# A change to a kernel

A Trainium2 kernel in raw Bass. Each change is traced through the code before it is run; then its result is given, and at the end why.

## The reference

~~~python
import numpy as np
import jax
import jax.numpy as jnp
def _softmax(x, axis=-1):
    return jax.nn.softmax(x, axis=axis)
def _gelu(x):
    return jax.nn.gelu(x, approximate=True)
def _silu(x):
    return jax.nn.silu(x)
def _sigmoid(x):
    return jax.nn.sigmoid(x)
def _layernorm(x, axis=-1, eps=1e-05):
    m = jnp.mean(x, axis=axis, keepdims=True)
    v = jnp.var(x, axis=axis, keepdims=True)
    return (x - m) / jnp.sqrt(v + eps)
def _scatter_add(tgt, idx, src, axis=0):
    return tgt.at[idx].add(src)
def _segment_sum(src, seg, n):
    return jax.ops.segment_sum(src, seg, n)
kernel_name = 'mk_macaron_d1_jaxref_r8_cd50b3'
def setup_inputs(seed: int=0):
    np.random.seed(seed)
    _w = jnp.asarray
    def _L0_attn_setup():
        import jax, jax.numpy as jnp
        import numpy as np
        B, S, D = (4, 256, 128)
        def _wkv(k, v, time_decay, u):
            w = -jnp.exp(time_decay)
            b, s, d = k.shape
            aa = jnp.zeros((b, d), k.dtype)
            bb = jnp.zeros((b, d), k.dtype)
            pp = jnp.full((b, d), -1e+30, k.dtype)
            def step(carry, kv):
                aa, bb, pp = carry
                kk, vv = kv
                ww = u + kk
                p = jnp.maximum(pp, ww)
                e1 = jnp.exp(pp - p)
                e2 = jnp.exp(ww - p)
                out = (e1 * aa + e2 * vv) / (e1 * bb + e2)
                ww2 = w + pp
                p2 = jnp.maximum(ww2, kk)
                e1b = jnp.exp(ww2 - p2)
                e2b = jnp.exp(kk - p2)
                return ((e1b * aa + e2b * vv, e1b * bb + e2b, p2), out)
            _, outs = jax.lax.scan(step, (aa, bb, pp), (k.transpose(1, 0, 2), v.transpose(1, 0, 2)))
            return outs.transpose(1, 0, 2)
        key = jax.random.key(seed)
        ks = jax.random.split(key, 10)
        s = 0.02
        return {'x': jax.random.normal(ks[0], (B, S, D), jnp.float32), 'time_mix_k': jax.random.uniform(ks[1], (1, 1, D), jnp.float32), 'time_mix_v': jax.random.uniform(ks[2], (1, 1, D), jnp.float32), 'time_mix_r': jax.random.uniform(ks[3], (1, 1, D), jnp.float32), 'time_decay': jax.random.normal(ks[4], (D,), jnp.float32) * 0.1, 'time_first': jax.random.normal(ks[5], (D,), jnp.float32) * 0.1, 'Wk': jax.random.normal(ks[6], (D, D), jnp.float32) * s, 'Wv': jax.random.normal(ks[7], (D, D), jnp.float32) * s, 'Wr': jax.random.normal(ks[8], (D, D), jnp.float32) * s, 'Wo': jax.random.normal(ks[9], (D, D), jnp.float32) * s}
    _L0_attn_in = _L0_attn_setup()
    def _L0_ffn_setup():
        import jax, jax.numpy as jnp
        import numpy as np
        TOP_K = 2
        key = jax.random.key(seed)
        ks = jax.random.split(key, 5)
        B, T, D, F, E = (4, 256, 128, 512, 8)
        s = 0.02
        return {'x': jax.random.normal(ks[0], (B, T, D), jnp.float32), 'gate_w': jax.random.normal(ks[1], (D, E), jnp.float32) * s, 'w1': jax.random.normal(ks[2], (E, D, F), jnp.float32) * s, 'w3': jax.random.normal(ks[3], (E, D, F), jnp.float32) * s, 'w2': jax.random.normal(ks[4], (E, F, D), jnp.float32) * s}
    _L0_ffn_in = _L0_ffn_setup()
    _d = {'L0_attn_x': _L0_attn_in['x'], 'L0_attn_time_mix_k': _L0_attn_in['time_mix_k'], 'L0_attn_time_mix_v': _L0_attn_in['time_mix_v'], 'L0_attn_time_mix_r': _L0_attn_in['time_mix_r'], 'L0_attn_time_decay': _L0_attn_in['time_decay'], 'L0_attn_time_first': _L0_attn_in['time_first'], 'L0_attn_Wk': _L0_attn_in['Wk'], 'L0_attn_Wv': _L0_attn_in['Wv'], 'L0_attn_Wr': _L0_attn_in['Wr'], 'L0_attn_Wo': _L0_attn_in['Wo'], 'L0_ffn_gate_w': _L0_ffn_in['gate_w'], 'L0_ffn_w1': _L0_ffn_in['w1'], 'L0_ffn_w3': _L0_ffn_in['w3'], 'L0_ffn_w2': _L0_ffn_in['w2']}
    _x0 = _d['L0_attn_x']
    _d['L0_attn_x'] = jax.random.normal(jax.random.fold_in(jax.random.key(seed), 1), (8, 512, 128), dtype=_x0.dtype)
    del _x0
    return _d
def reference(L0_attn_x, L0_attn_time_mix_k, L0_attn_time_mix_v, L0_attn_time_mix_r, L0_attn_time_decay, L0_attn_time_first, L0_attn_Wk, L0_attn_Wv, L0_attn_Wr, L0_attn_Wo, L0_ffn_gate_w, L0_ffn_w1, L0_ffn_w3, L0_ffn_w2):
    def _L0_attn_ref(x, time_mix_k, time_mix_v, time_mix_r, time_decay, time_first, Wk, Wv, Wr, Wo):
        import jax, jax.numpy as jnp
        import numpy as np
        B, S, D = (4, 256, 128)
        def _wkv(k, v, time_decay, u):
            w = -jnp.exp(time_decay)
            b, s, d = k.shape
            aa = jnp.zeros((b, d), k.dtype)
            bb = jnp.zeros((b, d), k.dtype)
            pp = jnp.full((b, d), -1e+30, k.dtype)
            def step(carry, kv):
                aa, bb, pp = carry
                kk, vv = kv
                ww = u + kk
                p = jnp.maximum(pp, ww)
                e1 = jnp.exp(pp - p)
                e2 = jnp.exp(ww - p)
                out = (e1 * aa + e2 * vv) / (e1 * bb + e2)
                ww2 = w + pp
                p2 = jnp.maximum(ww2, kk)
                e1b = jnp.exp(ww2 - p2)
                e2b = jnp.exp(kk - p2)
                return ((e1b * aa + e2b * vv, e1b * bb + e2b, p2), out)
            _, outs = jax.lax.scan(step, (aa, bb, pp), (k.transpose(1, 0, 2), v.transpose(1, 0, 2)))
            return outs.transpose(1, 0, 2)
        shifted = jnp.concatenate([jnp.zeros_like(x[:, :1, :]), x[:, :-1, :]], axis=1)
        xk = x * time_mix_k + shifted * (1.0 - time_mix_k)
        xv = x * time_mix_v + shifted * (1.0 - time_mix_v)
        xr = x * time_mix_r + shifted * (1.0 - time_mix_r)
        k = jnp.einsum('bsd,ed->bse', xk, Wk)
        v = jnp.einsum('bsd,ed->bse', xv, Wv)
        r = jax.nn.sigmoid(jnp.einsum('bsd,ed->bse', xr, Wr))
        wkv = _wkv(k, v, time_decay, time_first)
        out = jnp.einsum('bsd,ed->bse', r * wkv, Wo)
        return out
    def _L0_ffn_ref(x, gate_w, w1, w3, w2):
        import jax, jax.numpy as jnp
        import numpy as np
        TOP_K = 2
        logits = jnp.einsum('btd,de->bte', x, gate_w)
        probs = jax.nn.softmax(logits, axis=-1)
        expert_weights, expert_indices = jax.lax.top_k(probs, TOP_K)
        expert_weights = expert_weights / expert_weights.sum(-1, keepdims=True)
        E = w1.shape[0]
        out = jnp.zeros_like(x)
        for i in range(E):
            wi = jnp.where(expert_indices == i, expert_weights, 0.0).sum(-1)
            h = jax.nn.silu(jnp.einsum('btd,df->btf', x, w1[i])) * jnp.einsum('btd,df->btf', x, w3[i])
            out = out + jnp.einsum('btf,fd->btd', h, w2[i]) * wi[..., None]
        return out
    x = L0_attn_x
    x = x + 0.5 * _L0_ffn_ref(_layernorm(x, axis=-1), L0_ffn_gate_w, L0_ffn_w1, L0_ffn_w3, L0_ffn_w2)
    x = x + _L0_attn_ref(_layernorm(x, axis=-1), L0_attn_time_mix_k, L0_attn_time_mix_v, L0_attn_time_mix_r, L0_attn_time_decay, L0_attn_time_first, L0_attn_Wk, L0_attn_Wv, L0_attn_Wr, L0_attn_Wo)
    x = x + 0.5 * _L0_ffn_ref(_layernorm(x, axis=-1), L0_ffn_gate_w, L0_ffn_w1, L0_ffn_w3, L0_ffn_w2)
    return x
_drawn_inputs = setup_inputs
def setup_inputs(seed=0):
    import zlib
    import numpy as np
    out = dict(_drawn_inputs(seed))
    spreads = {}
    factors = {'L0_attn_time_mix_k': 8.0,
     'L0_attn_time_mix_v': 8.0,
     'L0_attn_time_mix_r': 8.0,
     'L0_attn_time_decay': 8.0,
     'L0_attn_time_first': 8.0,
     'L0_attn_Wk': 8.0,
     'L0_attn_Wv': 4.048,
     'L0_attn_Wr': 8.0,
     'L0_attn_Wo': 4.162,
     'L0_ffn_gate_w': 7.76,
     'L0_ffn_w1': 6.832,
     'L0_ffn_w3': 6.801,
     'L0_ffn_w2': 6.792}
    for name, (base, spread) in spreads.items():
        noise = np.random.default_rng([zlib.crc32(name.encode()), seed]).standard_normal(out[name].shape)
        drawn = base * np.exp(spread * noise) if base else spread * noise
        out[name] = jnp.asarray(drawn.astype(out[name].dtype))
    for name, factor in factors.items():
        out[name] = (out[name] * factor).astype(out[name].dtype)
    return out
~~~

## The kernel

This version passes the check below. Parts that the changes do not touch are left out, as marked.

~~~python
from collections import Counter, namedtuple
from contextlib import ExitStack
import concourse.bass as bass
from concourse import mybir
ALU = mybir.AluOpType
ACT = mybir.ActivationFunctionType
AX = mybir.AxisListType
F32 = mybir.dt.float32
F16 = mybir.dt.float16
BF16 = mybir.dt.bfloat16
I32 = mybir.dt.int32
U8 = mybir.dt.uint8
P = 128
B, S, D = 8, 512, 128
E, F, TOPK = 8, 512, 2
FC = F // P
JU = S // P
FIRST = (1, 2, 3, 2)
SECOND = (3, 3, 2)
UNITS = FIRST + SECOND
R1 = len(FIRST)
RUNS = len(UNITS)
SET = tuple(r % R1 for r in range(RUNS))
SETS = max(SET) + 1
U0 = tuple(sum(UNITS[r // R1 * R1:r]) for r in range(RUNS))
UG = max(UNITS)
JG = UG * JU
T = 128
STEPS = tuple((u * S * TOPK + E * (T - 1)) // T for u in UNITS)
SINGLES = E + 1
PAIRS = tuple((n - SINGLES) // 2 for n in STEPS)
NQ = tuple(n + SINGLES for n in PAIRS)
ROWS = tuple(max(STEPS[g::R1]) * T for g in range(SETS))
START = tuple(sum(STEPS[:r]) for r in range(RUNS + 1))
QSTART = tuple(sum(NQ[:r]) for r in range(RUNS + 1))
TILES = START[RUNS]
assert all(n == 2 * p + SINGLES for n, p in zip(STEPS, PAIRS)) and len(SECOND) <= R1
UPW, DNW = 4 * F // 2, FC * D
WORDS = UPW + DNW
EPS = 1e-5
WS = 64.0
MAGIC = 0x5F3759DF
NEG = -1e30
# ... lines 44 to 69 stand in the diff
        "act": {"norm": 1.9, "mnorm": 1.9, "hi": 0.6, "hi_m": 0.6, "xnT": 0.6, "keep": 0.2, "xT": 1.0, "k": 0.6,
                "v": 0.6, "r": 0.6, "exps": 1.9, "exps2": 2.3, "count": 0.2}}
ROOM = {"dve": 2.1, "act": 1.8}
RATE = 1.6
EARLY = -1
LEAD = 2
Chain = namedtuple("Chain", "steps run unit start follows done")
def make_plan():
    chains = []
    def chain(steps, run, b, first, follows=()):
        chains.append(Chain(steps, run, b, first, list(follows), []))
        return chains[-1]
    def route(run, normed):
        chain(CHOOSE, run, 0, 0, normed)
    mixed = {}
    gathered = {}
    route(1, [chain(TURNED, 1, b, 0) for b in range(UNITS[1])])
    for run in range(2, R1):
        route(run, [chain(NORM, run, b, 0) for b in range(UNITS[run])])
    for g in range(R1):
        for b in range(UNITS[g]):
            mixed[U0[g] + b] = gathered[g, b] = chain(MIX, g, b, 10 ** 6)
        for run in range(R1, RUNS):
            if U0[run] + UNITS[run] in range(U0[g] + 1, U0[g] + UNITS[g] + 1):
                route(run, [chain(NORM, run, b, 0, [mixed[U0[run] + b]]) for b in range(UNITS[run])])
    for run in range(R1, RUNS - 1):
        for b in range(UNITS[run]):
            gathered[run, b] = chain(FINISH, run, b, 10 ** 6)
    plan, early, one = [], range(UNITS[0]), range(UNITS[1])
    for b in early:
        plan += [(EARLY, "stats", 0, b)]
    plan += [(EARLY, "split", 0, 0), (EARLY, "rsqrt", 0, 0)]
    plan += [(EARLY, step, 0, b) for b in early for step in ("norm", "hi")]
    plan += [(EARLY, "split", 0, 1)]
    plan += [(EARLY, "lo", 0, b) for b in early]
    for b in early:
        plan += [(EARLY, step, 0, b) for step in ("turn", "xnT", "logits")]
        plan += [(EARLY, "split", 0, 2 + e) for e in range(2) if b == UNITS[0] - 1]
        plan += [(EARLY, "keep", 0, b)]
    plan += [(EARLY, step, 0, 0) for step, _ in CHOOSE]
    plan += [(EARLY, "stats", 1, b) for b in one] + [(EARLY, "split", 0, 4), (EARLY, "rsqrt", 1, 0)]
    plan += [(EARLY, "split", 0, e) for e in range(5, E)]
# ... lines 112 to 119 stand in the diff
    clock, tile, entered = -1, -1, -1
    while tile < TILES - 1 or any(len(c.done) < len(c.steps) for c in chains):
        clock += 1
        if tile < TILES - 1 and not any(tile + 1 > START[run] - LEAD and left[run] for run in left):
            tile += 1
        wanted = set()
        for eng in ROOM:
            load[eng] = max(0, load[eng] - ROOM[eng])
        for run in range(RUNS - 1):
            if tile == START[run + 1] + SKEW != entered:
                for b in range(UNITS[run]):
                    ask(clock + 1, tile + (8 if run < R1 else 60) + b, "gather", run, b)
                    plan.append((tile, "gather", run, b))
        entered = tile
        room = min(room + RATE, 2 * RATE)
        while room >= 1 and any(w[1] <= clock for w in waiting):
            first = min(w for w in waiting if w[1] <= clock)
            _, _, name, run, b, many = first
# ... lines 138 to 145 left out
        for k, (steps, run, b, start, follows, done) in enumerate(chains):
            lane = [c for c in chains[:k] if c.steps is steps]
            while len(done) < len(steps):
                step, at = steps[len(done)]
# ... lines 150 to 160 left out
                if (step == "xT" and any(c.done and len(c.done) < MIX_DONE for c in lane[:-1])
                        or step == "keep" and any(len(c.done) < 2 or c.done[1] >= clock for c in chains
                                                  if c.steps is CHOOSE and c.run < run)
                        or run != 1 and any(step in COST[eng] and load[eng] >= ROOM[eng] for eng in COST)):
# ... lines 165 to 168 left out
                    held[what] = k
                for eng in COST:
                    load[eng] += COST[eng].get(step, 0)
                done.append(clock)
# ... lines 173 to 179 stand in the diff
    order = [p[1:] for p in PLAN if p[1] in steps]
    return order.index(upto) + 1
def run_of(t):
    return max(r for r in range(RUNS) if START[r] <= t)
def tile_of(t):
    run = run_of(t)
    i = t - START[run]
    if i < 2 * PAIRS[run]:
        return QSTART[run] + i // 2, i % 2, 2
    return QSTART[run] + i - PAIRS[run], 0, 1
TILE_OF = [tile_of(t) for t in range(TILES)]
FIRST_STEP = [next(t for t in range(TILES) if TILE_OF[t][0] == q) for q in range(QSTART[RUNS])]
def last_step(q):
    return FIRST_STEP[q] + TILE_OF[FIRST_STEP[q]][2] - 1
def wait(eng, sem, value):
    if not isinstance(value, int) or value > 0:
        eng.wait_ge(sem, value)
def in_order(tile, step, before_tiles=None):
    for _, name, run, b in (p for p in PLAN if p[0] == EARLY):
        step(name, run, b)
    if before_tiles:
        before_tiles()
    for t in range(TILES):
        tile(t)
        for _, name, run, b in (p for p in PLAN if p[0] == t):
            step(name, run, b)
def last_steps(step):
    for _, name, run, b in (p for p in PLAN if p[0] == TILES):
        step(name, run, b)
def macaron_kernel(nc, x, channel_vecs, att_w, gate, w1, w3, w2, out):
    with ExitStack() as ctx:
        def sb(name, shape, dt=F32):
            return ctx.enter_context(nc.sbuf_tensor(name, shape, dt))
        def ps(name, shape, dt=F32):
# ... lines 214 to 220 stand in the diff
        shared = sb("shared", [P, 2 * E * F])
        gate_w = sb("gate_w", [P, E])
        att_raw = sb("att_raw", [P, 4, D])
        qkv_f = sb("qkv_f", [P, 6, D])
        qkv_w = sb("qkv_w", [P, 6, 2, D], F16)
        vecs = sb("vecs", [P, 5])
        omix = sb("omix", [P, 3])
        wdec = sb("wdec", [P, 2])
        wfull = sb("wfull", [P, S])
        ident = sb("ident", [P, P])
# ... lines 231 to 237 stand in the diff
        mv = sb("mv", [P, B, JU, 2])
        var = sb("var", [P, B, JU])
        bits = sb("bits", [P, B, JU], I32)
        rstd = sb("rstd", [P, B, JU])
# ... lines 242 to 248 stand in the diff
        picks = sb("picks", [P, TOPK, JG, E])
        placed = sb("placed", [P, TOPK, JG, E])
        mx = [sb(f"mx{i}", [P, JG]) for i in range(2)]
        kx = sb("kx", [P, JG])
# ... lines 253 to 259 left out
        tcmp = sb("tcmp", [P, max(NQ), E])
        teid = sb("teid", [P, max(NQ)])
        slotf = sb("slotf", [P, TOPK, JG])
        slot = sb("slot", [P, 2, B * JU], I32)
# ... lines 264 to 275 stand in the diff
        tr = sb("tr", [P, 2, S])
        stage_w = shared[:].rearrange("p (a k f) -> p a k f", a=2, k=E)
        used = [0]
        def part(cols):
            used[0] += cols
            return shared[:, used[0] - cols:used[0]]
        pp, aa, bb = (part(S + 1) for _ in range(3))
        dd, mn, e1, kv, num, den, tm, att = (part(S) for _ in range(8))
        mxx, e2 = (part(2 * S).rearrange("p (a s) -> p a s", a=2) for _ in range(2))
        pa = [ps(f"pa{q}", [P, FC * T]) for q in range(2)]
        pb = [ps(f"pb{q}", [P, FC * T]) for q in range(2)]
        pT = ps("pT", [P, 2, 2 * T], F16)
        py = ps("py", [P, D])
        bkA = ps("bkA", [P, S])
        bkB = ps("bkB", [P, S])
        s_x = [sem(f"x_in{g}") for g in range(R1)]
# ... lines 292 to 297 left out
        s_fill = [sem(f"rows_zeroed{g}") for g in range(SETS)]
        s_rest = [sem(f"more_rows_zeroed{g}") for g in range(SETS)]
# ... lines 300 to 312 left out
        s_aread = sem("bankA_read")
        s_bfull = sem("bankB_full")
        s_bread = sem("bankB_read")
        s_chosen = sem("chosen_made")
# ... lines 317 to 322 stand in the diff
        s_rT = sem("tile_copied")
        s_up1 = sem("w1_up_done")
        s_up3 = sem("w3_up_done")
        s_sil = sem("silu_done")
        s_h = sem("h_made")
# ... lines 328 to 341 stand in the diff
        NORMS = ("norm", "mnorm")
        RSQRTS = ("rsqrt", "mrsqrt")
        SPLITS = {"norm": "hi", "mnorm": "hi_m"}
# ... lines 345 to 350 stand in the diff
        def _(sp):
            xv = x.rearrange("b (j p) d -> p (b j) d", p=P)
            ov = out.rearrange("b (j p) d -> p (b j) d", p=P)
            def load_x(g):
                js = slice(U0[g] * JU, (U0[g] + UNITS[g]) * JU)
# ... lines 356 to 362 stand in the diff
            load_x(0)
            sp.dma_start(gate_w[:], gate).then_inc(s_gate, 16)
            sp.dma_start(vecs[:], channel_vecs).then_inc(s_vecs, 16)
            stage(0)
# ... lines 367 to 370 left out
            sp.wait_ge(s_zrow, 1)
            fill(0, 0, STEPS[0] * T, s_fill)
            sp.dma_start(att_raw[:], att_w).then_inc(s_attw, 16)
            for e in range(E):
                sp.dma_start(ffn_w[:, e, UPW:WORDS].rearrange("p (c d) -> p c d", d=D),
                             w2[e, :, :].rearrange("(c p) d -> p c d", p=P)).then_inc(s_w2, 16)
            for g in range(1, R1):
                fill(g, 0, STEPS[g] * T, s_fill)
                if g > 1:
                    load_x(g)
            for g in range(SETS):
                if ROWS[g] > STEPS[g] * T:
                    fill(g, STEPS[g] * T, ROWS[g], s_rest)
            def load(q):
# ... lines 385 to 392 stand in the diff
                             ).then_inc(s_rin[q % SLOTS], 16)
            def store(t):
                run = run_of(t)
                at = (t - START[run]) * T
                sp.wait_ge(s_yrow, t + 1)
                sp.dma_start(rows_out[SET[run]][at:at + T, :], yrow[:, t % YSLOTS, :]
                             ).then_inc(s_yst[t % YSLOTS], 16)
# ... lines 400 to 412 stand in the diff
                    step(name, run, b)
            last_steps(step)
            sp.wait_ge(s_out, 16 * B)
        @block.gpsimd
        def _(pool):
# ... lines 418 to 423 left out
                               pattern=[[-1, P]], channel_multiplier=1).then_inc(s_const, 1)
            pool.wait_ge(s_const, 4)
            pool.tensor_copy(ident16[:], ident[:]).then_inc(s_const, 1)
            pool.iota(e_desc[:], [[0, JG], [-1, E]], E, 0, allow_small_or_imprecise_dtypes=True).then_inc(s_const, 1)
# ... lines 428 to 468 stand in the diff
            act.activation(wdec[:, 0:1], vecs[:, 3:4], ACT.Exp).then_inc(s_wexp, 1)
            def split(e):
                act.wait_ge(s_stage[e], 32)
                act.activation(up_w[:, e, 0::2, :], stage_w[:, :, e, :], ACT.Copy, scale=WS).then_inc(s_uphi, 1)
            def split_mix():
                act.wait_ge(s_qf, 1)
                act.activation(qkv_w[:, :, 0, :], qkv_f[:], ACT.Copy, scale=WS).then_inc(s_qhi, 1)
            def copy_T(q):
                n = TILE_OF[FIRST_STEP[q]][2] * T
                act.wait_ge(s_turn, q + 1)
                if q >= 2:
                    act.wait_ge(s_up3, last_step(q - 2) + 1)
                act.activation(rT[:, q % 2, :, 0:n], pT[:, :, 0:n], ACT.Copy).then_inc(s_rT, 1)
# ... lines 482 to 488 stand in the diff
                act.wait_ge(s_up1, t + 1)
                act.activation(sil[:, t % 2, :], pa[t % 2][:], ACT.Silu, scale=1.0 / WS).then_inc(s_sil, 1)
                if t >= SKEW:
                    copy_y(t - SKEW)
            def normalise(name, run, b):
                u, js = units(run, b)
                i, at = count(NORMS, (name, run, b)), xn_slot(name, run, b)
                scale = "mrsqrt" if name == "mnorm" else "rsqrt"
                act.wait_ge(s_rstd, count(RSQRTS, (scale, run, 0 if (scale, run < 2) == ("rsqrt", True) else b)))
                if i > XSLOTS:
                    order = [p[1:] for p in PLAN if p[1] in NORMS]
                    old, orun, ob = order[i - XSLOTS - 1]
                    act.wait_ge(s_lo, count(("lo", "lo_m"), ("lo" if old == "norm" else "lo_m", orun, ob)))
                    if old == "norm":
                        act.wait_ge(s_afull, count(A_STEPS, ("turn", orun, ob)))
                for j in range(JU):
                    ins = act.activation(xn[:, at, j, :], xres[:, js, :][:, j, :], ACT.Identity,
                                         bias=shift[:, u, j:j + 1], scale=rstd[:, u, j:j + 1])
                ins.then_inc(s_xn, 1)
            def step(name, run, b):
                u, js = units(run, b)
# ... lines 510 to 514 left out
                if name in ("hi", "hi_m"):
                    src = ("norm" if name == "hi" else "mnorm", run, b)
                    act.wait_ge(s_xn, count(NORMS, src))
                    act.activation(parts[:, js, 0:D], xn[:, xn_slot(*src), :, :], ACT.Copy).then_inc(s_hi, 1)
                if name == "xnT":
                    act.wait_ge(s_afull, count(A_STEPS, ("turn", run, b)))
                    wait(act, s_bfull, count(("xnT",), me) and last_logits(run, b))
                    act.activation(xnT[:], bkA[:], ACT.Copy).then_inc(s_aread, 1)
                if name == "keep":
                    act.wait_ge(s_bfull, count(B_STEPS, ("logits", run, b)))
                    wait(act, s_chosen, run)
                    act.activation(logit[:, b * JU:(b + 1) * JU, :],
                                   bkB[:, 0:JU * E].rearrange("p (j e) -> p j e", e=E), ACT.Copy).then_inc(s_bread, 1)
                if name == "count":
                    act.wait_ge(s_chosen, run + 1)
                    jg = JU * UNITS[run]
                    act.activation(ed[:, 0, 0:jg], ed[:, 1, 0:jg], ACT.Tanh, scale=0.5).then_inc(s_ed, 1)
                if name == "xT":
                    act.wait_ge(s_afull, count(A_STEPS, ("turn_m", run, b)))
                    act.activation(xT[:, u % 2, :, 2:S + 2], bkA[:].bitcast(F16).rearrange("p (h s) -> p h s", h=2),
                                   ACT.Copy).then_inc(s_aread, 1)
                if name == "k":
                    act.wait_ge(s_bfull, count(B_STEPS, ("pk", run, b)))
                    wait(act, s_att, count(("att",), ("att", run, b)) - 2)
                    act.activation(kk[:, u % 2, :], bkB[:], ACT.Copy, scale=1.0 / WS).then_inc(s_bread, 1)
                if name == "v":
                    act.wait_ge(s_afull, count(A_STEPS, ("pv", run, b)))
                    act.activation(vv[:, u % 2, :], bkA[:], ACT.Copy, scale=0.5 / WS).then_inc(s_aread, 1)
                if name == "r":
                    act.wait_ge(s_bfull, count(B_STEPS, ("pr", run, b)))
                    act.activation(tr[:, u % 2, :], bkB[:], ACT.Tanh, scale=0.5 / WS).then_inc(s_bread, 1)
                if name == "exps":
                    act.wait_ge(s_min, count(("gaps",), ("gaps", run, b)))
                    wait(act, s_sums, count(("weigh",), ("weigh", run, b)) - 1)
                    act.activation(e1, mn, ACT.Exp)
                if name == "exps2":
                    act.activation(e2[:], mxx[:], ACT.Exp, scale=-1.0).then_inc(s_exp, 1)
# ... lines 552 to 559 left out
        def _(dve):
            chained = [0]
            def link(ins):
                chained[0] += 1
                ins.then_inc(s_chain, 1)
                dve.wait_ge(s_chain, chained[0])
            dve.memset(zrow[:], 0.0).then_inc(s_zrow, 1)
# ... lines 567 to 573 left out
            def statistics(run, b):
                u, js = units(run, b)
                for j in range(JU):
                    ins = dve.bn_stats(stats[:, j, :], xres[:, js, :][:, j, :])
                link(ins)
                for j in range(JU):
                    ins = dve.bn_aggr(mv[:, u, j, :], stats[:, j, :])
                link(ins)
            def rsqrt(bs):
# ... lines 583 to 594 left out
                dve.scalar_tensor_tensor(shift[:, bs, :], mv[:, bs, :, 0], -1.0, r, ALU.mult,
                                         ALU.mult).then_inc(s_rstd, 1)
            def parts_lo(name, run, b):
                u, js = units(run, b)
                src = ("norm" if name == "lo" else "mnorm", run, b)
                dve.wait_ge(s_xn, count(NORMS, src))
                dve.wait_ge(s_hi, count(("hi", "hi_m"), (SPLITS[src[0]], run, b)))
                dve.tensor_tensor(parts[:, js, D:2 * D], xn[:, xn_slot(*src), :, :], parts[:, js, 0:D],
                                  ALU.subtract).then_inc(s_lo, 1)
            def pick_expert(run, c):
                jg = JU * UNITS[run]
# ... lines 606 to 608 left out
                if c == 0:
                    dve.wait_ge(s_const, 7)
                    dve.wait_ge(s_bread, max(count(B_STEPS, ("logits", run, b)) for b in range(UNITS[run])))
# ... lines 612 to 619 left out
                else:
                    wait(dve, s_ed, run)
                    dve.tensor_tensor(ed[:, 1, 0:jg], mx[1][:, 0:jg], mx[0][:, 0:jg], ALU.subtract)
                    dve.tensor_tensor(chosen[:, 0:jg, :], picks[:, 0, 0:jg, :], picks[:, 1, 0:jg, :],
                                      ALU.add).then_inc(s_chosen, 1)
            def place(run):
                pairs, singles, low, base, more = (ne[:, i, :] for i in range(5))
                dve.wait_ge(s_bfull, count(B_STEPS, ("count", run, 0)))
                dve.tensor_scalar(nei[:, 0, :], bkB[:, 0:E], float(T - 1), None, ALU.add).then_inc(s_bread, 1)
# ... lines 629 to 640 left out
            def place2(run):
                jg = JU * UNITS[run]
                js = slice(U0[run] * JU, U0[run] * JU + jg)
                at, inside, both = rt[0][:, 0:jg, :], rt[1][:, 0:jg, :], placed[:, :, 0:jg, :]
# ... lines 645 to 647 left out
                dve.tensor_tensor(at, bkA[:, 0:jg * E].rearrange("p (j e) -> p j e", e=E), each(3),
                                  ALU.add).then_inc(s_aread, 1)
# ... lines 650 to 652 left out
                link(dve.tensor_tensor(at, at, inside, ALU.add))
                link(dve.tensor_tensor(both, picks[:, :, 0:jg, :], at[:, None, :, :].to_broadcast([P, TOPK, jg, E]),
                                       ALU.mult))
                link(dve.tensor_reduce(slotf[:, :, 0:jg], both, AX.X, ALU.add))
                dve.tensor_copy(slot[:, :, js], slotf[:, :, 0:jg]).then_inc(s_slots, 1)
            def tiles(run):
                np, nq = PAIRS[run], NQ[run]
                dve.tensor_tensor(tcmp[:, 0:np, :], t_iota[:, 0:np, :], pc[:, None, 1:].to_broadcast([P, np, E]),
                                  ALU.is_ge)
                link(dve.tensor_tensor(tcmp[:, np:nq, :], t_iota[:, 0:SINGLES, :],
                                       sc[:, None, 1:].to_broadcast([P, SINGLES, E]), ALU.is_ge))
                te = teid[:, 0:nq]
                link(dve.tensor_reduce(te, tcmp[:, 0:nq, :], AX.X, ALU.add))
                dve.tensor_scalar(eid[:, QSTART[run]:QSTART[run + 1]], te, float(E - 1), float(WORDS), ALU.min,
                                  ALU.mult).then_inc(s_eid, 1)
            def expert_weights(run):
                jg = JU * UNITS[run]
# ... lines 670 to 677 stand in the diff
                                         ALU.mult, ALU.subtract).then_inc(s_uplo, 1)
            def weights():
                dve.wait_ge(s_attw, 16)
                dve.wait_ge(s_vecs, 16)
                dve.wait_ge(s_wexp, 1)
                dve.wait_ge(s_uplo, E)
                dve.tensor_scalar(omix[:], vecs[:, 0:3], -1.0, 1.0, ALU.mult, ALU.add)
                link(dve.tensor_scalar(wdec[:, 0:1], wdec[:, 0:1], -1.0, None, ALU.mult))
                dve.tensor_tensor(wdec[:, 1:2], wdec[:, 0:1], vecs[:, 4:5], ALU.add)
                dve.tensor_scalar(wfull[:], wfull[:], wdec[:, 0:1], None, ALU.add)
                for i in range(3):
                    dve.tensor_scalar(qkv_f[:, i, :], att_raw[:, i, :], vecs[:, i:i + 1], None, ALU.mult)
                    ins = dve.tensor_scalar(qkv_f[:, 3 + i, :], att_raw[:, i, :], omix[:, i:i + 1], None, ALU.mult)
                ins.then_inc(s_qf, 1)
# ... lines 692 to 694 left out
            def split_mix():
                dve.wait_ge(s_qf, 1)
                dve.wait_ge(s_qhi, 1)
                dve.scalar_tensor_tensor(qkv_w[:, :, 1, :], qkv_f[:], WS, qkv_w[:, :, 0, :],
                                         ALU.mult, ALU.subtract).then_inc(s_qlo, 1)
            def tile(t):
                dve.wait_ge(s_sil, t + 1)
                dve.wait_ge(s_up3, t + 1)
# ... lines 703 to 731 stand in the diff
                if name in ("lo", "lo_m"):
                    parts_lo(name, run, b)
                if name == "pick":
                    pick_expert(run, 0)
                if name == "pick2":
                    pick_expert(run, 1)
                if name == "place":
                    place(run)
                if name == "place2":
                    place2(run)
                if name == "tiles":
                    tiles(run)
                if name == "weights":
                    expert_weights(run)
                if name == "peak":
                    dve.wait_ge(s_bread, count(B_STEPS, ("pk", run, b)))
                    link(dve.tensor_tensor_scan(pp[:, 1:], wfull[:], k, NEG, ALU.add, ALU.max))
                    link(dve.scalar_tensor_tensor(dd, pp[:, 0:S], vecs[:, 4:5], k, ALU.subtract, ALU.subtract))
                if name == "gaps":
                    wait(dve, s_exp, count(("exps2",), ("exps2", run, b)) - 1)
                    dve.tensor_scalar(mn, dd, wdec[:, 1:2], 0.0, ALU.add, ALU.min)
                    dve.tensor_scalar(mxx[:, 0, :], dd, -STEEP, None, ALU.max)
                    dve.tensor_scalar(mxx[:, 1, :], dd, wdec[:, 1:2], 0.0, ALU.add, ALU.max).then_inc(s_min, 1)
# ... lines 755 to 762 left out
                if name == "weigh":
                    dve.tensor_tensor(num, num, aa[:, 0:S], ALU.add)
                    dve.tensor_tensor(den, bb[:, 0:S], e2[:, 0, :], ALU.add).then_inc(s_sums, 1)
# ... lines 766 to 772 left out
                if name == "att":
                    link(dve.reciprocal(tm[:, 3 * S // 4:], den[:, 3 * S // 4:]))
                    dve.tensor_tensor(att, num, tm, ALU.mult).then_inc(s_att, 1)
                if name == "add":
                    u, js = units(run, b)
                    at = count(A_STEPS, ("out", run, b))
                    dve.wait_ge(s_afull, at)
                    dve.tensor_tensor(xres[:, js, :], xres[:, js, :], bkA[:].rearrange("p (j d) -> p j d", d=D),
                                      ALU.add).then_inc(s_aread, 1)
                    dve.wait_ge(s_aread, at)
# ... lines 783 to 786 left out
            in_order(tile_and_mix, step, before_tiles=weights)
            last_steps(step)
        @block.tensor
        def _(pe):
            pe.wait_ge(s_const, 7)
            weight_bytes = ffn_w[:].rearrange("p e w -> p (e w)").bitcast(U8)
            def turn_tile(q):
                pe.wait_ge(s_rin[q % SLOTS], 16 * (q // SLOTS + 1))
                wait(pe, s_rT, q)
                for n in range(TILE_OF[FIRST_STEP[q]][2]):
                    for part in range(2):
                        mm = pe.transpose(pT[:, part, n * T:(n + 1) * T],
                                          rin[:, q % SLOTS, n, part * D:(part + 1) * D], ident16[:])
                mm.then_inc(s_turn, 1)
            def up(t, bank, w):
                q, half, n = TILE_OF[t]
                cols = n * T
                for i in range(FC // n):
                    c = half * (FC // n) + i
                    for k, (wp, xp) in enumerate(((0, 0), (0, 1), (1, 0))):
                        at = 2 * ((w + wp) * F + c * P)
                        mm = pe.matmul(bank[:, i * cols:(i + 1) * cols],
                                       weight_bytes[:, bass.ds(experts[q] * 4 + at, 2 * P)].bitcast(F16),
                                       rT[:, q % 2, xp, 0:cols], start=(k == 0), stop=(k == 2))
                return mm
            def down(t):
                q, block, n = TILE_OF[t]
                cols, per = n * T, FC // n
                wait(pe, s_yrow, t)
                for c in range(FC):
                    w = weight_bytes[:, bass.ds(experts[q] * 4 + 4 * (UPW + c * D), 4 * D)].bitcast(F32)
                    at = c % per * cols + block * T
                    mm = pe.matmul(py[:], h[:, (FIRST_STEP[q] + c // per) % RING, at:at + T], w, start=(c == 0),
# ... lines 820 to 822 left out
            def load_experts(run):
                pe.wait_ge(s_eid, run + 1)
                _, found = nc.values_load_multi_w_load_instructions(
# ... lines 826 to 830 left out
            def tile(t):
                q, half, _ = TILE_OF[t]
# ... lines 833 to 836 left out
                wait(pe, s_h, t - 1)
# ... lines 838 to 843 left out
            def bank_free(s_read, uses):
                wait(pe, s_read, uses - 1)
# ... lines 846 to 853 left out
            def step(name, run, b):
                u, js = units(run, b)
# ... lines 856 to 860 left out
                if name == "turn":
                    pe.wait_ge(s_xn, count(NORMS, ("norm", run, b)))
# ... lines 863 to 872 left out
                if name == "count":
                    pe.wait_ge(s_chosen, run + 1)
                    jg = UNITS[run] * JU
# ... lines 876 to 885 left out
                if name == "turn_m":
                    pe.wait_ge(s_lo, count(("lo", "lo_m"), ("lo_m", run, b)))
# ... lines 888 to 893 left out
                if name == "pk":
                    pe.wait_ge(s_qlo, 1)
                    pe.wait_ge(s_aread, count(A_STEPS, ("turn_m", run, b)))
# ... lines 897 to 912 left out
            pe.wait_ge(s_h, TILES)
# ... lines 914 to 939 left out
~~~

## The check

Each version is built for the chip and then run in the instruction-level simulator with its race detector on. The run must end, and the outputs must be finite and agree with the reference within bounds. A version can fail by a data race, a semaphore race, a deadlock, NaN or inf, wrong values, a read of memory that it has not written, or a refusal by the build. The simulator fills memory that was never written with NaN and refuses most reads of bytes that still belong to an earlier tile. The race detector takes semaphore waits and drains, with what follows from them, as order. Queue order serves between TensorE's matmuls and transposes, except in the row-tile case below; on another engine it does not order a compute instruction's write after an earlier compute instruction's read, whatever the distance. It also counts as data races, when nothing orders them, two engines on one PSUM bank and 32-partition quadrant, reads included; two matmuls from different row tiles of one tiling mode into one bank and quadrant; and two Pool instructions in which different Q7 cores both read or both write the same 16 partitions, the cores being counted from each operand's start partition. A wait on an engine's compute instruction covers its earlier compute instructions. Most reads of SBUF or PSUM bytes last written under another tensor's name are refused, padding included.

## Change 1, to the kernel above

~~~diff
--- before.py
+++ after.py
@@ -44,26 +44,28 @@
 BIG = 3e38
 STEEP = 60.0
 XSLOTS = 3
-SLOTS = 3
+AHEAD = 3
+SLOTS = 7
+RW = 2 * D + 2
 YSLOTS = 4
 RING = 6
 SKEW = 3
 NORM = [("stats", 0), ("rsqrt", 0), ("norm", 1), ("hi", 1), ("lo", 1), ("turn", 2), ("xnT", 2), ("logits", 3),
         ("keep", 3)]
 TURNED = [("turn", 0), ("xnT", 0), ("logits", 1), ("keep", 1)]
-MIX = [("combine", 0), ("mstats", 1), ("mrsqrt", 1), ("mnorm", 2), ("hi_m", 2), ("lo_m", 2), ("turn_m", 4),
+MIX = [("mstats", 0), ("mrsqrt", 0), ("mnorm", 2), ("hi_m", 2), ("lo_m", 2), ("turn_m", 4),
        ("xT", 4), ("pk", 5), ("k", 5), ("pv", 5), ("v", 5), ("peak", 5), ("pr", 6), ("r", 6), ("gaps", 6),
        ("exps", 7), ("exps2", 7), ("sum_a", 8), ("sum_b", 9), ("weigh", 9), ("divide", 10), ("divide2", 11),
        ("att", 11), ("out", 13), ("add", 13)]
-CHOOSE = [("pick", 0), ("pick2", 0), ("count", 2), ("place", 2), ("place2", 2), ("scatter", 2), ("tiles", 3),
-          ("weights", 3)]
-FINISH = [("combine", 0), ("write", 3)]
+CHOOSE = [("pick", 0), ("pick2", 0), ("count", 2), ("place", 2), ("weights", 2), ("place2", 2), ("scatter", 2),
+          ("tiles", 3)]
+FINISH = [("write", 0)]
 MIX_DONE = [step for step, _ in MIX].index("att") + 1
 HOLDS = [("turn", "A", "xnT"), ("turn_m", "A", "xT"), ("pv", "A", "v"), ("out", "A", "add"), ("count", "A", "place2"),
          ("logits", "B", "keep"), ("pk", "B", "k"), ("pr", "B", "r"), ("count", "B", "place"),
-         ("norm", "xn", "lo"), ("mnorm", "xn", "lo_m"), ("xnT", "xnT", "keep"), ("pick", "routing", "weights"),
+         ("norm", "xn", "lo"), ("mnorm", "xn", "lo_m"), ("xnT", "xnT", "keep"), ("pick", "routing", "tiles"),
          ("peak", "gaps", "exps2"), ("exps", "exps", "weigh"), ("sum_a", "sums", "att")]
-COST = {"dve": {"combine": 2.8, "stats": 1.7, "mstats": 1.7, "rsqrt": 2.3, "mrsqrt": 2.3, "lo": 0.7, "lo_m": 0.7,
+COST = {"dve": {"stats": 1.7, "mstats": 1.7, "rsqrt": 2.3, "mrsqrt": 2.3, "lo": 0.7, "lo_m": 0.7,
                 "peak": 2.0, "gaps": 1.4, "sum_a": 1.9, "sum_b": 1.9, "weigh": 1.4, "divide": 1.6, "divide2": 1.8,
                 "att": 1.6, "add": 0.7, "pick": 1.6, "pick2": 1.8, "place": 2.5, "place2": 1.6, "tiles": 1.1,
                 "weights": 0.3},
@@ -112,8 +114,8 @@
     plan += [(EARLY, step, 1, b) for b in one for step in ("norm", "hi", "lo")]
     transfers, waiting = [], []
     def ask(ready, due, name, run, b):
-        many = [(u, j, c) for u in ([b] if name == "gather" else range(UNITS[run])) for j in range(JU)
-                for c in range(TOPK)]
+        many = [(u, j, c) for c in range(TOPK) for u in ([b] if name == "gather" else range(UNITS[run]))
+                for j in range(JU)]
         waiting.append((due, ready, name, run, b, many))
     held, load, room = {}, Counter(), 0
     left = {run: UNITS[run] * JU * TOPK for run in range(1, RUNS)}
@@ -173,7 +175,7 @@
                 plan.append((tile, step, run, b))
                 if step == "scatter":
                     ask(clock + 1, START[run] - 3, "scatter", run, 0)
-    last = [(TILES, step, RUNS - 1, b) for step in ("gather", "combine", "write") for b in range(UNITS[-1])]
+    last = [(TILES, step, RUNS - 1, b) for step in ("gather", "write") for b in range(UNITS[-1])]
     return plan + last, transfers
 PLAN, TRANSFERS = make_plan()
 def count(steps, upto):
@@ -214,7 +216,7 @@
             return ctx.enter_context(nc.psum_tensor(name, shape, dt))
         def sem(name):
             return ctx.enter_context(nc.semaphore(name))
-        rows_in = [nc.dram_tensor(f"rows_in{g}", (ROWS[g], 2 * D), F16, kind="Internal").ap() for g in range(SETS)]
+        rows_in = [nc.dram_tensor(f"rows_in{g}", (ROWS[g], RW), F16, kind="Internal").ap() for g in range(SETS)]
         rows_out = [nc.dram_tensor(f"rows_out{g}", (ROWS[g], D), F32, kind="Internal").ap() for g in range(SETS)]
         xres = sb("xres", [P, B * JU, D])
         ffn_w = sb("ffn_w", [P, E, WORDS])
@@ -231,7 +233,7 @@
         ident16 = sb("ident16", [P, P], F16)
         upper = sb("upper", [P, P], BF16)
         ones16 = sb("ones16", [P, P], BF16)
-        zrow = sb("zrow", [P, 2 * D], F16)
+        zrow = sb("zrow", [P, RW], F16)
         e_desc = sb("e_desc", [P, JG, E])
         t_iota = sb("t_iota", [P, max(PAIRS + (SINGLES,)), E])
         stats = sb("stats", [P, JU, 6])
@@ -242,7 +244,7 @@
         shift = sb("shift", [P, B, JU])
         nwt = sb("nwt", [P, B, JU])
         xn = sb("xn", [P, XSLOTS, JU, D])
-        parts = sb("parts", [P, B * JU, 2 * D], F16)
+        parts = sb("parts", [P, B * JU, RW], F16)
         xnT = sb("xnT", [P, S])
         logit = sb("logit", [P, JG, E])
         rt = [sb(f"rt{i}", [P, JG, E]) for i in range(2)]
@@ -264,12 +266,11 @@
         wts = sb("wts", [P, 2, B * JU])
         ed = sb("ed", [P, 2, JG])
         eid = sb("eid", [P, QSTART[RUNS]], I32)
-        rin = sb("rin", [P, SLOTS, 2, 2 * D], F16)
+        rin = sb("rin", [P, SLOTS, 2, RW], F16)
         rT = sb("rT", [P, 2, 2, 2 * T], F16)
         sil = sb("sil", [P, 2, FC * T])
         h = sb("h", [P, RING, FC * T])
         yrow = sb("yrow", [P, YSLOTS, D])
-        yg = sb("yg", [P, UG, TOPK, JU, D])
         xT = sb("xT", [P, 2, 2, S + 2], F16)
         kk = sb("kk", [P, 2, S])
         vv = sb("vv", [P, 2, S])
@@ -317,6 +318,9 @@
         s_ed = sem("gap_exp_made")
         s_slots = sem("slots_made")
         s_eid = sem("tile_experts_made")
+        s_wts = sem("weights_made")
+        s_sc0 = [sem(f"first_scattered{b}") for b in range(UG)]
+        s_second = sem("second_weights_set")
         s_scat = [sem(f"scattered{g}") for g in range(SETS)]
         s_rin = [sem(f"tile_in{i}") for i in range(SLOTS)]
         s_turn = sem("tile_turned")
@@ -328,14 +332,15 @@
         s_y = sem("down_done")
         s_yrow = sem("y_copied")
         s_yst = [sem(f"y_stored{i}") for i in range(YSLOTS)]
-        s_gat = [sem(f"gathered{b}") for b in range(UG)]
-        s_comb = sem("combined")
+        s_first = [[sem(f"first_added{b}_{j}") for j in range(JU)] for b in range(UG)]
+        s_both = [sem(f"both_added{b}") for b in range(UG)]
         s_min = sem("minmax_made")
         s_exp = sem("exps_made")
         s_sums = sem("sums_made")
         s_att = sem("att_made")
         s_out = sem("out_stored")
         up_w = ffn_w[:, :, 0:UPW].bitcast(F16).rearrange("p e (a f) -> p e a f", a=4)
+        weight_col = parts[:, :, 2 * D:RW].bitcast(F32).rearrange("p j o -> p (j o)")
         block = ctx.enter_context(nc.Block())
         A_STEPS = ("turn", "turn_m", "pv", "out", "count")
         B_STEPS = ("logits", "pk", "pr", "count")
@@ -345,6 +350,8 @@
         def units(run, b):
             u = U0[run] + b
             return u, slice(u * JU, (u + 1) * JU)
+        def additions(run, b):
+            return [p[2] for p in PLAN if p[1] == "gather" and p[3] == b].index(run) + 1
         def xn_slot(name, run, b):
             return (count(NORMS, (name, run, b)) - 1) % XSLOTS
         @block.sync
@@ -356,7 +363,7 @@
                 sp.dma_start(xres[:, js, :], xv[:, js, :]).then_inc(s_x[g], 16)
             def fill(g, start, end, filled):
                 rows = rows_in[g][start:end, :].rearrange("(r p) c -> p r c", p=P)
-                sp.dma_start(rows, zrow[:, None, :].to_broadcast([P, (end - start) // P, 2 * D])).then_inc(filled[g], 16)
+                sp.dma_start(rows, zrow[:, None, :].to_broadcast([P, (end - start) // P, RW])).then_inc(filled[g], 16)
             def stage(e):
                 for n, a in enumerate((w1, w3)):
                     sp.dma_start(stage_w[:, n, e, :], a[e, :, :]).then_inc(s_stage[e], 16)
@@ -385,8 +392,9 @@
                 t = FIRST_STEP[q]
                 run, n = run_of(t), TILE_OF[t][2]
                 if t == START[run]:
-                    sp.wait_ge(s_scat[SET[run]], 16 * TOPK * JU * sum(UNITS[SET[run]:run + 1:R1]))
-                wait(sp, s_turn, q - SLOTS + 1)
+                    sp.wait_ge(s_scat[SET[run]], 16 * JU * sum(UNITS[SET[run]:run + 1:R1]))
+                if q >= SLOTS:
+                    sp.wait_ge(s_yrow, last_step(q - SLOTS) + 1)
                 at = (t - START[run]) * T
                 sp.dma_start(rin[:, q % SLOTS, 0:n, :],
                              rows_in[SET[run]][at:at + n * T, :].rearrange("(n p) c -> p n c", p=P)
@@ -400,13 +408,13 @@
             def step(name, run, b):
                 if name == "write":
                     u, js = units(run, b)
-                    sp.wait_ge(s_comb, count(("combine",), ("combine", run, b)))
+                    sp.wait_ge(s_both[b], 16 * JU * additions(run, b))
                     sp.dma_start(ov[:, js, :], xres[:, js, :]).then_inc(s_out, 16)
-            for q in range(SLOTS):
+            for q in range(AHEAD):
                 load(q)
             for t in range(TILES + SKEW + 1):
-                if t < TILES and TILE_OF[t][1] == 0 and TILE_OF[t][0] + SLOTS < QSTART[RUNS]:
-                    load(TILE_OF[t][0] + SLOTS)
+                if t < TILES and TILE_OF[t][1] == 0 and TILE_OF[t][0] + AHEAD < QSTART[RUNS]:
+                    load(TILE_OF[t][0] + AHEAD)
                 if t > SKEW:
                     store(t - SKEW - 1)
                 for _, name, run, b in (p for p in PLAN if p[0] == t < TILES):
@@ -428,41 +436,48 @@
             pool.iota(t_iota[:], [[1, max(PAIRS + (SINGLES,))], [0, E]], 0, 0, allow_small_or_imprecise_dtypes=True).then_inc(s_const, 1)
             def scatter(run, b, j, c):
                 g = SET[run]
-                at = (U0[run] + b) * JU + j
+                u, js = units(run, b)
+                at = u * JU + j
                 if (b, j, c) == (0, 0, 0):
                     pool.wait_ge(s_slots, run + 1)
+                    pool.wait_ge(s_wts, run + 1)
                     pool.wait_ge(s_lo, max(count(("lo", "lo_m"), ("lo", run, i)) for i in range(UNITS[run])))
                     pool.wait_ge(s_fill[g], 16)
                     if run >= R1 and ROWS[g] > STEPS[g] * T:
                         pool.wait_ge(s_rest[g], 16)
+                if (j, c) == (0, 1):
+                    pool.wait_ge(s_sc0[b], 16 * JU * len([r for r in range(run + 1) if UNITS[r] > b]))
+                    pool.tensor_copy(weight_col[:, js], wts[:, 1, js]).then_inc(s_second, 1)
+                    pool.wait_ge(s_second, sum(UNITS[:run]) + b + 1)
                 pool.indirect_dma_start(
                     rows_in[g][:], bass.IndirectOffsetOnAxis(ap=slot[:, c, at:at + 1], axis=0),
-                    parts[:, at, :], None).then_inc(s_scat[g], 16)
+                    parts[:, at, :], None).then_inc(s_scat[g] if c else s_sc0[b], 16)
             def gather(run, b, j, c):
-                at = (U0[run] + b) * JU + j
+                u, _ = units(run, b)
+                at = u * JU + j
                 if (b, j, c) == (0, 0, 0):
                     for k in range(YSLOTS):
                         pool.wait_ge(s_yst[k], 16 * len(range(k, START[run + 1], YSLOTS)))
-                if (j, c) == (0, 0):
-                    before = [p[1:] for p in PLAN if p[1] == "gather" and p[3] == b]
-                    at_b = before.index(("gather", run, b))
-                    if at_b:
-                        pool.wait_ge(s_comb, count(("combine",), ("combine", before[at_b - 1][1], b)))
+                if c:
+                    pool.wait_ge(s_first[b][j], 16 * additions(run, b))
                 pool.indirect_dma_start(
-                    yg[:, b, c, j, :], None, rows_out[SET[run]][0:STEPS[run] * T, :],
-                    bass.IndirectOffsetOnAxis(ap=slot[:, c, at:at + 1], axis=0)).then_inc(s_gat[b], 16)
-            def every(run, units):
-                return [(run, b, j, c) for b in units for j in range(JU) for c in range(TOPK)]
-            for one in every(0, range(UNITS[0])):
-                scatter(*one)
+                    xres[:, at, :], None, rows_out[SET[run]][0:STEPS[run] * T, :],
+                    bass.IndirectOffsetOnAxis(ap=slot[:, c, at:at + 1], axis=0), compute_op=ALU.add
+                    ).then_inc(s_both[b] if c else s_first[b][j], 16)
+            for c in range(TOPK):
+                for b in range(UNITS[0]):
+                    for j in range(JU):
+                        scatter(0, b, j, c)
             for gate, name, *one in TRANSFERS:
                 wait(pool, s_h, gate)
                 if name == "scatter":
                     scatter(*one)
                 else:
                     gather(*one)
-            for one in every(RUNS - 1, range(UNITS[-1])):
-                gather(*one)
+            for b in range(UNITS[-1]):
+                for c in range(TOPK):
+                    for j in range(JU):
+                        gather(RUNS - 1, b, j, c)
         @block.scalar
         def _(act):
             act.wait_ge(s_vecs, 16)
@@ -482,7 +497,9 @@
             def copy_y(t):
                 act.wait_ge(s_y, t + 1)
                 wait(act, s_yst[t % YSLOTS], 16 * (t // YSLOTS))
-                act.activation(yrow[:, t % YSLOTS, :], py[:], ACT.Copy).then_inc(s_yrow, 1)
+                q, block, _ = TILE_OF[t]
+                act.activation(yrow[:, t % YSLOTS, :], py[:], ACT.Copy,
+                               scale=rin[:, q % SLOTS, block, 2 * D:RW].bitcast(F32)).then_inc(s_yrow, 1)
             def tile(t):
                 if t + 1 < TILES and TILE_OF[t + 1][1] == 0:
                     copy_T(TILE_OF[t + 1][0])
@@ -670,8 +687,8 @@
                 js = slice(U0[run] * JU, U0[run] * JU + jg)
                 dve.wait_ge(s_ed, run + 1)
                 half = 0.25 / WS
-                dve.tensor_scalar(wts[:, 0, js], ed[:, 0, 0:jg], -half, half, ALU.mult, ALU.add)
-                dve.tensor_scalar(wts[:, 1, js], ed[:, 0, 0:jg], half, half, ALU.mult, ALU.add)
+                dve.tensor_scalar(weight_col[:, js], ed[:, 0, 0:jg], -half, half, ALU.mult, ALU.add)
+                dve.tensor_scalar(wts[:, 1, js], ed[:, 0, 0:jg], half, half, ALU.mult, ALU.add).then_inc(s_wts, 1)
             def split(e):
                 dve.wait_ge(s_uphi, e + 1)
                 dve.scalar_tensor_tensor(up_w[:, e, 1::2, :], stage_w[:, :, e, :], WS, up_w[:, e, 0::2, :],
@@ -703,29 +720,16 @@
                 if t >= RING:
                     dve.wait_ge(s_y, last_step(TILE_OF[t - RING][0]) + 1)
                 dve.tensor_tensor(h[:, t % RING, :], sil[:, t % 2, :], pb[t % 2][:], ALU.mult).then_inc(s_h, 1)
-            def combine(run, b):
-                u, js = units(run, b)
-                runs = [p[2] for p in PLAN if p[1] == "gather" and p[3] == b]
-                dve.wait_ge(s_gat[b], 16 * TOPK * JU * (runs.index(run) + 1))
-                for c in range(TOPK):
-                    for j in range(JU):
-                        xj = xres[:, js, :][:, j, :]
-                        ins = dve.scalar_tensor_tensor(xj, yg[:, b, c, j, :], wts[:, c, u * JU + j:u * JU + j + 1],
-                                                       xj, ALU.mult, ALU.add)
-                    if c == 0:
-                        link(ins)
-                ins.then_inc(s_comb, 1)
-                dve.wait_ge(s_comb, count(("combine",), ("combine", run, b)))
             def step(name, run, b):
                 u, _ = units(run, b)
                 k, v, r = kk[:, u % 2, :], vv[:, u % 2, :], tr[:, u % 2, :]
                 if name == "split":
                     split(b)
-                if name == "combine":
-                    combine(run, b)
                 if name in ("stats", "mstats"):
                     if name == "stats" and run < R1:
                         dve.wait_ge(s_x[run], 16)
+                    if name == "mstats":
+                        dve.wait_ge(s_both[b], 16 * JU * additions(run, b))
                     statistics(run, b)
                 if name in ("rsqrt", "mrsqrt"):
                     rsqrt(slice(u, u + (UNITS[run] if name == "rsqrt" and run < 2 else 1)))
~~~

### Trace

1. Hunks in order.
 - Constants: `SLOTS` 3 to 7, `AHEAD = 3`, `RW = 258`; "combine" leaves `MIX`, `FINISH` and `COST`; "weights" moves before "place2"; the routing hold ends at "tiles".
 - `ask`: c becomes the outer index. `last` loses "combine".
 - `rows_in`, `zrow`, `parts`, `rin` widen to RW; `yg` is removed.
 - Semaphores `s_wts`, `s_sc0`, `s_second`, `s_first`, `s_both` are new; `s_gat`, `s_comb` go; `weight_col` is a view of `parts`; `additions` counts gathers per b.
 - SP: `fill` width, `load` waits, "write" wait, prefetch by `AHEAD`.
 - Pool: a copy of the second weight between scatters; gathers accumulate into `xres`.
 - ACT: `copy_y` scales by a `rin` column.
 - DVE: the first weight goes to `weight_col`; `combine` is removed; "mstats" waits on `s_both`.

2. Sizes and alignment. A row is 516 bytes; the weight sits at byte 512, so `parts` weights are at 516·j+512 and `rin` weights at 516·k+512, all multiples of 4. The Trainium skill's SBUF page requires an element-size start, which holds for fp32. `parts` grows 128 bytes and `rin` 3072 to 7224, while `yg` frees 3·2·4·128·4 = 12288. Space shrinks. Net semaphores rise by about 20; the total stands partly in left-out lines.

3. The view `rearrange("p j o -> p (j o)")` merges j (step 129 fp32) with a dimension of size one. No address is ambiguous, since o contributes nothing. How the builder merges a size-one dimension is not printed.

4. Who writes weight bytes before the first read? `tensor_scalar(weight_col[:, js], ...)` precedes the `wts[:, 1, js]` instruction that carries `s_wts`; a wait on the latter covers the former. Pool waits `pool.wait_ge(s_wts, run + 1)` at (0,0,0). For run 0, "weights" waits `s_ed` 1, which ACT's "count" gives after `s_chosen` 1; DVE has passed "pick2" by then. No cycle. The values are 0.25/WS·(1∓tanh), as before, including the 0.5 factor.

5. Scatter, run 0 (one unit). Four c=0 DMAs raise `s_sc0[0]` to 64. At (0,1) Pool waits 16·4·1 = 64, copies, sets `s_second` to 1, waits for 0+0+1. Then c=1 goes out. Run 1, b=1: runs with UNITS>1 up to 1 number one, so 64 on `s_sc0[1]`; `s_second` awaits 1+1+1 = 3, the third copy. Run 6, b=1: runs 1 to 6, six, 384; second is 14+2 = 16. Every wait is for the full total issued, so no partial count can satisfy it. Does overwriting the column hurt c=0 reads in flight? That same wait covers unit b's DMAs, and other units occupy other bytes.

6. `load` now waits only c=1: `16 * JU * sum(...)`. Run 4 on set 0: 16·4·(1+3) = 256, exactly the c=1 increments of both runs. First-choice rows are complete because every c=1 scatter of b was issued after `s_sc0[b]`.

7. Second-pass reuse. Run 4's weights write units 0 to 2, earlier read by scatters of runs 0 and 1. Those scatters reach SP through `s_scat`, then `s_rin`, turn, down, `s_yrow`, `s_yst`, gather, `s_both`, and DVE waits in "mstats" before it norms those units. The DVE write follows. `hi_m` on ACT follows through `s_rstd` and `s_xn`.

8. Padding rows. `fill` writes all RW columns of the zero row, so unassigned rows have weight 0 at first; later stale rows keep finite data and no slot points to them.

9. Does `copy_y` take the right row? `load` maps "(n p) c -> p n c", so block n, partition p is row n·128+p. `down` uses `at = c % per * cols + block * T`, so `py` partition p is token p of that block. With t=0: q 0, block 0, n 2; t=1: block 1; t=6 (run 0 has 3 pairs): q 3, block 0, n 1. The scale index matches, and the store address follows t. The operand is [P,1] fp32 in SBUF beside a PSUM input, a form the ScalarE page allows as a per-partition scale.

10. `rin` lifetime. `load(q)` waits `s_yrow` at `last_step(q - SLOTS) + 1`. For q=7 that is the copy of q 0's second block, t=1, value 2; it comes after the turn of q 0 too, so the removed `s_turn` wait is subsumed. Hang? With single tiles, trip t loads q0+3 and waits for the copy of tile t−4, which ACT makes in `tile(t-1)`. That needs tiles up to t−1 and the turn for t, whose load was issued at least three trips earlier. For pairs the wait is older still, t−7. At the end `load` stops by `TILE_OF[t][0] + AHEAD < QSTART[RUNS]`. `s_rin` per slot is consumed before that slot is loaded again.

11. Gathers. c=0 adds for all j, then c=1 waits `s_first[b][j]` at 16·additions. The DMA page warns that an accumulate beside another access of the same bytes loses writes; this wait separates the two additions. Pool is the issuing engine the page names for accumulation. Earlier `xres` reads by ACT's norm precede `s_lo`, hence the scatter, the tiles and the gather. Within one run and one c, destinations are distinct `at` columns.

12. Removed block: `combine` and Pool's `s_comb` wait. The latter also kept the next run's increments of the same b from an unfinished wait. Can run r+1 satisfy `s_both[b]` for run r? Starts are 0, 15, 38, 69, 92, 123, 154, 177. Run 0 gathers enter at tile 18, run 1 at 41, run 2 at 72, run 3 at 95. Gather r+1 waits `s_yst` for all tiles of run r+1, and those need DVE's `h`. So if "mstats" of run r stands in DVE's stream before those tiles, order follows. For runs 0 and 1 more than 20 tiles lie between.

13. The closest first-pass case is mstats(2,1) against gather(3,1). It is the first step of its chain, holds nothing, and depends on eight transfers after b=0's eight, at 1.6 per clock, so about 10 clocks after tile 72 without competition. Run 4's scatter competes, but tiles stall at 90 until that is finished, while clocks continue. Gather(3,1) c=1 comes after twelve transfers from tile 95. The start lines are left out; the printed rates put mstats well ahead.

14. Second pass. SP's writes of run 4 b come shortly after 126 and before store(153) at trip 157, on which run 5's gather depends. Run 5's writes stand at trip 176 at latest; run 6's gathers need store(176) at trip 180. Ordered. SP's wait cannot hold up its own gather: the stores that run 4's gather needs end at trip 126, before any write.

15. Readiness of the adds for others: ACT's `mnorm` follows `s_rstd` after "mstats"; the later DVE "add" follows on DVE itself; "write" waits `16 * JU * additions`, run 6 b=0 being the seventh, 448.

16. Weighing. No certain fault appears. Residual risks are the size-one merge, the left-out plan lines behind step 13, and f16-typed transport of fp32 bits, which a plain copy leaves intact. The riskiest access is the accumulating gather into `xres`, closed by `pool.wait_ge(s_first[b][j], 16 * additions(run, b))` and the `s_both` waits. The forecast is a pass.

Verdict before the run: it passes the check (chance of passing: 75 in 100).

### Result

The version produced NaN or inf.

~~~text
NonfiniteError: parts has 1 nan elements, 0.0030281007751937986%
~~~

## Trying a fix

The message counts one NaN in a read of `parts`. One over 0.0030281% is 33024 elements, or 128 partitions times RW = 258: the source `parts[:, at, :]` of one scatter, read as F16. The change put an fp32 weight in each row's last two F16 columns. The weight's low half is mantissa bits; where its bits 14 to 10 are all ones and the ten below are not zero, it is an F16 NaN although the weight is finite. An unwritten column would hold NaN in all 128 partitions, not in one. Step 16 named this transport but dismissed it. The row has to travel as 129 fp32 words: the weight is then itself, and a pair of finite F16 values never has an all-ones fp32 exponent. `load` reads the same bits from `rows_in` as F16, so it needs this too, with `zrow` to match.

~~~diff
--- before.py
+++ after.py
@@ -217,5 +217,5 @@
         def sem(name):
             return ctx.enter_context(nc.semaphore(name))
-        rows_in = [nc.dram_tensor(f"rows_in{g}", (ROWS[g], RW), F16, kind="Internal").ap() for g in range(SETS)]
+        rows_in = [nc.dram_tensor(f"rows_in{g}", (ROWS[g], RW // 2), F32, kind="Internal").ap() for g in range(SETS)]
         rows_out = [nc.dram_tensor(f"rows_out{g}", (ROWS[g], D), F32, kind="Internal").ap() for g in range(SETS)]
         xres = sb("xres", [P, B * JU, D])
@@ -234,5 +234,5 @@
         upper = sb("upper", [P, P], BF16)
         ones16 = sb("ones16", [P, P], BF16)
-        zrow = sb("zrow", [P, RW], F16)
+        zrow = sb("zrow", [P, RW // 2])
         e_desc = sb("e_desc", [P, JG, E])
         t_iota = sb("t_iota", [P, max(PAIRS + (SINGLES,)), E])
@@ -364,5 +364,5 @@
             def fill(g, start, end, filled):
                 rows = rows_in[g][start:end, :].rearrange("(r p) c -> p r c", p=P)
-                sp.dma_start(rows, zrow[:, None, :].to_broadcast([P, (end - start) // P, RW])).then_inc(filled[g], 16)
+                sp.dma_start(rows, zrow[:, None, :].to_broadcast([P, (end - start) // P, RW // 2])).then_inc(filled[g], 16)
             def stage(e):
                 for n, a in enumerate((w1, w3)):
@@ -397,5 +397,5 @@
                     sp.wait_ge(s_yrow, last_step(q - SLOTS) + 1)
                 at = (t - START[run]) * T
-                sp.dma_start(rin[:, q % SLOTS, 0:n, :],
+                sp.dma_start(rin[:, q % SLOTS, 0:n, :].bitcast(F32),
                              rows_in[SET[run]][at:at + n * T, :].rearrange("(n p) c -> p n c", p=P)
                              ).then_inc(s_rin[q % SLOTS], 16)
@@ -452,5 +452,5 @@
                 pool.indirect_dma_start(
                     rows_in[g][:], bass.IndirectOffsetOnAxis(ap=slot[:, c, at:at + 1], axis=0),
-                    parts[:, at, :], None).then_inc(s_scat[g] if c else s_sc0[b], 16)
+                    parts[:, at, :].bitcast(F32), None).then_inc(s_scat[g] if c else s_sc0[b], 16)
             def gather(run, b, j, c):
                 u, _ = units(run, b)
~~~

Every transfer of a row now reads and writes 129 fp32 words, the same 516 bytes, so no finite value is misread as NaN and no DMA casts. Offsets stay multiples of 4, and sizes, waits and counts do not change. The bitcasts follow the form of `weight_col`. What remains is what the first scatter hid: the accumulating gathers into `xres`, the scale operand in `copy_y` and the order argued in steps 12 to 14. A pass is likely. Chance of passing: 80 in 100.

The patched version passed the check.

The run confirms that reading the row as fp32 clears the reported NaN and shows no second fault, though the patched version was not run on a chip. The patch only quiets the check: the same 516 bytes of each row move under the same waits. It gives up no overlap and no part of the change. The `zrow`, `fill` and `load` hunks were not tested alone, so the run does not prove that each was needed.

## Why change 1 failed

The rule that decides the case comes from the message: the simulator judges an operand's values in the type of the view through which it is read, a plain transfer's source included. Before the change the rows of `parts` held only the `hi` and `lo` float16 halves, and both weights stayed in the fp32 tensor `wts`, so no read met fp32 bits as float16.

The high half cannot be the culprit: weights lie between 0 and 0.5/64, whose bits are 0x3C000000. Which scatter met the NaN is not shown, so the words "the first scatter" in the try are not established. The Trainium skill's DMA page gives a plain copy as memcpy and a cast only where dtypes differ; on that footing a chip would not be harmed. Not run.

The trace in hindsight. Step 16 named the place, "f16-typed transport of fp32 bits", then dismissed it with "which a plain copy leaves intact". That holds for the bytes, but it assumed without a test that the simulator never judges a DMA operand's values in the type of the view through which it is read. Its choice of the accumulating gather as the riskiest access was not borne out: that access stands unchanged in the patched version, which passed.

Step 2 checked only the address of the bitcast weight, and step 5 followed the scatters only for ordering. About one bit pattern in 32 has all float16 exponent bits set, and each scatter carries 128 weights, so a check by arithmetic was within reach. Step 8's "finite data" holds for the values, not for the F16 reading of the weight halves.

Step 13's margin is an estimate from printed rates, not a closing line. The recounted starts, semaphore totals and byte sums stand.

To carry over. When a change packs fp32 bits into a buffer declared float16, read each half as float16 at every access that covers those bits in the narrow type, plain DMA copies included. Moving the row as fp32, with its finite float16 pairs inside, avoids the false NaN.
